# A change to a kernel

A Trainium2 kernel in raw Bass. Each change is traced through the code before it is run; then its result is given, and at the end why.

## The inputs

From the reference program:

~~~python
kernel_name = 'mk_seq_postln_d1_jaxref_r8_7a7bdb'
~~~

The reference program's inputs, by name, type and shape:

~~~text
L0_attn_x: float32 [4, 1024, 128]
L0_attn_time_decay: float32 [128]
L0_attn_time_first: float32 [128]
L0_attn_time_mix_k: float32 [1, 1, 128]
L0_attn_time_mix_v: float32 [1, 1, 128]
L0_attn_time_mix_r: float32 [1, 1, 128]
L0_attn_W_key: float32 [128, 128]
L0_attn_W_value: float32 [128, 128]
L0_attn_W_receptance: float32 [128, 128]
L0_attn_W_output: float32 [128, 128]
L0_ffn_centroids: float32 [8, 128]
L0_ffn_routing_bias: float32 [8]
L0_ffn_Wfc_r: float32 [8, 512, 128]
L0_ffn_Wproj_r: float32 [8, 128, 512]
L0_ffn_Wfc_sh: float32 [2, 512, 128]
L0_ffn_Wproj_sh: float32 [2, 128, 512]
~~~

## The kernel

This version passes the check below. Parts that the changes do not touch are left out, as marked.

~~~python
from contextlib import ExitStack
import numpy as np
import concourse.bass as bass
from concourse import mybir
ALU = mybir.AluOpType
ACT = mybir.ActivationFunctionType
AX_X = mybir.AxisListType.X
F32 = mybir.dt.float32
F16 = mybir.dt.float16
I32 = mybir.dt.int32
U32 = mybir.dt.uint32
P = 128
B, T, C = 4, 1024, 128
TOKENS = B * T
CH = 512
TILES = CH // P
CHUNKS = TOKENS // CH
HALVES = T // CH
NT = TOKENS // P
E = 8
NS = 2
TOP_K = 2
FF = 512
FC = FF // P
SF = NS * FC
UT = 256
UH = UT // P
CAP = TOKENS + UT
ROW = 2 * C + 2
DUMP = E * CAP
UNITS = (TOP_K * TOKENS + E * (UT - 1)) // UT
RING = 4
BODY = 2 * RING
assert (UNITS + 1) % BODY == 0
EXPERT_BITS = E.bit_length() - 1
EPS = 1e-5
RSQRT_LINKS = 8
SW = 64.0
SX = 64.0
SH = 16.0
K_ID, K_I8, K_EB, K_EN, K_IU, K_END = np.cumsum([0, P, TILES * E, E, E, UNITS]).tolist()
class Chunk:
    def __init__(self, half, par):
        self.half, self.par, self.n = half, par, half * 2 + par
class Unit:
    def __init__(self, g, j):
        self.g, self.j = g, j
        self.n = g * BODY + (j - 1)
        self.buf = (j - 1) % RING
        self.turn = g * (BODY // RING) + (j - 1) // RING
        self.first = isinstance(g, int) and self.n < RING
    def back(self, k):
        return Unit(self.g, self.j - k)
FIRST_UNITS = [Unit(0, j) for j in range(1, BODY)]
LAST_UNIT = Unit((UNITS + 1) // BODY - 1, BODY - 1)
PASSES = (UNITS + 1) // BODY
LAST0, LAST1 = (Chunk(CHUNKS // 2 - 1, i) for i in range(2))
def build(nc, xT, w_att, vecs, w_sh, w_rt, cent, bias, kf, kh, kid, out):
    ctx = ExitStack()
    with ctx:
        def sb(name, shape, dt=F32):
            return ctx.enter_context(nc.sbuf_tensor(name, shape, dt))
        def sem(name):
            return ctx.enter_context(nc.semaphore(name))
        sorted_x = nc.dram_tensor("sorted_x", (DUMP + UT, ROW), F16, kind="Internal").ap()
        routed_y = nc.dram_tensor("routed_y", (TOKENS * TOP_K, C), F32, kind="Internal").ap()
# ... lines 67 to 73 left out
        before = half_consts[:, P:2 * P]
# ... lines 75 to 93 left out
        expd = sb("expd", [P, 2, 2, CH])
# ... lines 95 to 177 left out
        ps = ctx.enter_context(nc.psum_tensor("ps", [P, 8, 512], F32))
        K, V, R, ATT = (ps[:, i, :] for i in range(4))
        HID = [hid[i // 2][:, i % 2 * CH:(i % 2 + 1) * CH] for i in range(4)]
        TR = ps[:, 4, :].bitcast(F16).rearrange("p (s n) -> p s n", s=2)
        FCB = [ps[:, 5 + i, :] for i in range(2)]
        Y = ps[:, 7, :]
        LOGIT = ps[:, 3, 0:TILES * E]
        RANK = ps[:, 2, 64:64 + TILES * E]
        TOTAL = ps[:, 2, 128:128 + E]
        FCU = [ps[:, 2 * i:2 * i + 2, :].rearrange("p b n -> p (b n)") for i in range(2)]
        TRU = [ps[:, 4 + i, 0:UT].bitcast(F16).rearrange("p (s n) -> p s n", s=2) for i in range(2)]
        YU = [ps[:, 6 + i, 0:UH * C] for i in range(2)]
# ... lines 190 to 205 left out
        o_done, p_done, q_done = sem("o_done"), sem("p_done"), sem("q_done")
        diff_done = sem("diff_done")
        relu_done = sem("relu_done")
        first_relu = sem("first_relu")
        exp_state = sem("exp_state")
        exp_out = sem("exp_out")
# ... lines 212 to 215 left out
        aq_done = sem("aq_done")
# ... lines 217 to 293 left out
        def _(sp):
            def load_chunk(c):
                first = isinstance(c.half, int) and c.half == 0
                if not first:
                    sp.wait_ge(att_ready, c.n - 1)
                src = xT[:, bass.ds(c.half, 1), c.par * CH:c.par * CH + CH + 1]
                sp.dma_start(xt[c.par][:, :], src.rearrange("p a n -> p (a n)")).then_inc(xt_in[c.par], 16)
                if not first:
                    sp.wait_ge(w_low, c.n - 1)
                sp.dma_start(stage[c.par][:, :],
                             w_rt[bass.ds(c.n, 1), :, :].rearrange("a p n -> (a p) n")).then_inc(stage_in[c.par], 16)
# ... lines 305 to 324 left out
            def load_unit(u):
                r = sp.value_load(unit_row[0:1, bass.ds(u.n, 1)], min_val=0, max_val=DUMP)
                if not u.first:
                    sp.wait_ge(u_turned, u.n - RING + 1)
                    sp.wait_ge(u_ids, u.n - RING + 1)
                sp.dma_start(xs[u.buf][:, :, :],
                             sorted_x[bass.ds(r, UT), :].rearrange("(j p) w -> p j w", p=P)).then_inc(xs_in[u.buf], 16)
# ... lines 332 to 344 left out
            for n in range(CHUNKS):
                if n < CHUNKS - 2:
                    sp.wait_ge(fin_done, (n + 1) * TILES)
                elif n == CHUNKS - 2:
                    sp.wait_ge(fin_done, (n + 1) * TILES - 1)
                    sp.wait_ge(fin_last, 1)
# ... lines 351 to 357 left out
            def mix_x(c, i, bank, ready):
                nc.tensor.matmul(bank, att_w[:, i, 0, :], xt[c.par][:, 1:CH + 1], start=True, stop=False)
                nc.tensor.matmul(bank, att_w[:, i, 1, :], xt[c.par][:, 0:CH], start=False, stop=True).then_inc(ready, 1)
            def turn(c):
                pe.wait_ge(rows_done, c.n * 2 + 2)
                for s in range(2):
                    for t in range(TILES):
                        mm = nc.tensor.transpose(TR[:, s, t * P:(t + 1) * P], rows[c.par][:, t, s * C:(s + 1) * C], ident_h)
                mm.then_inc(turned, 1)
            def route(c):
                pe.wait_ge(x1t_done, c.n + 1)
                for t in range(TILES):
                    for i, (s, w) in enumerate(((0, 0), (0, 1), (1, 0))):
                        mm = nc.tensor.matmul(LOGIT[:, t * E:(t + 1) * E], x1t[c.par][:, s, t * P:(t + 1) * P], cent_w[:, w, :],
                                              start=(t == 0 and i == 0), stop=(i == 2), skip_group_check=True)
                mm.then_inc(logit_ready, 1)
            def rank(c):
                pe.wait_ge(chosen_done, c.n + 1)
                for t in range(TILES):
                    for s in range(t + 1):
                        nc.tensor.matmul(RANK[:, t * E:(t + 1) * E], before if s == t else ones_h, chosen[:, s * E:(s + 1) * E],
                                         start=(t == 0), stop=(s == t), skip_group_check=True)
                for s in range(TILES):
                    mm = nc.tensor.matmul(TOTAL, ones_h, chosen[:, s * E:(s + 1) * E], start=False, stop=(s == TILES - 1),
                                          skip_group_check=True)
                mm.then_inc(rank_ready, 1)
            def shared_fc(c, f):
                n = c.n * SF + f
                if not (isinstance(n, int) and n < 2):
                    pe.wait_ge(hid_done, n - 1)
                for i, (w, s) in enumerate(((0, 0), (0, 1), (1, 0))):
                    mm = nc.tensor.matmul(FCB[f % 2], sh_w[:, w, f * P:(f + 1) * P], x1t[c.par][:, s, :],
                                          start=(i == 0), stop=(i == 2))
                mm.then_inc(fc_ready, 1)
            def shared_proj(c, f):
                if f == 0 and not (isinstance(c.n, int) and c.n == 0):
                    pe.wait_ge(base_done, c.n)
                pe.wait_ge(hid_done, c.n * SF + f + 1)
                for t in range(TILES):
                    mm = nc.tensor.matmul(Y[:, t * C:(t + 1) * C], HID[f % 4][:, t * P:(t + 1) * P], sh_raw[:, 1, f * P:(f + 1) * P],
                                          start=(f == 0 and t == 0), stop=(f == SF - 1), skip_group_check=True)
                mm.then_inc(proj_done, 1)
            def attend_out(c):
                for t in range(TILES):
                    if t % (TILES // 2) == 0:
                        pe.wait_ge(gated_done, c.n * 2 + t // (TILES // 2) + 1)
                    o = ATT[:, t * P:(t + 1) * P]
                    nc.tensor.matmul(o, gated[:, t * P:(t + 1) * P], att_raw[:, 3, :], start=(t == 0), stop=False, skip_group_check=True)
                    mm = nc.tensor.matmul(o, xt[c.par][:, 1 + t * P:1 + (t + 1) * P], ident, start=False, stop=True,
                                          skip_group_check=True)
                mm.then_inc(att_ready, 1)
# ... lines 409 to 434 left out
            def mix_k(c):
                pe.wait_ge(xt_in[c.par], c.half * 16 + 16)
                if not (isinstance(c.n, int) and c.n == 0):
                    pe.wait_ge(diff_done, c.n * 2)
                mix_x(c, 0, K, k_ready)
# ... lines 440 to 456 left out
            def unit_turn(u):
                pe.wait_ge(xs_in[u.buf], (u.turn + 1) * 16)
                if not (isinstance(u.n, int) and u.n < 2):
                    pe.wait_ge(u_xt, u.n - 1)
                for s in range(2):
                    for k in range(UH):
                        mm = nc.tensor.transpose(TRU[u.buf % 2][:, s, k * P:(k + 1) * P], xs[u.buf][:, k, s * C:(s + 1) * C], ident_h)
                mm.then_inc(u_turned, 1)
            def experts_of(n):
                words = nc.values_load_multi_w_load_instructions(
                    codes[0:1, bass.ds(n, 1), :].rearrange("p a n -> p (a n)"), engines=[mybir.EngineType.PE],
                    min_val=0, max_val=E ** (RING + 1) - 1)[1]
                return [(words[0] >> (EXPERT_BITS * i)) & (E - 1) for i in range(RING + 1)] + \
                       [(words[1] >> (EXPERT_BITS * i)) & (E - 1) for i in range(1, RING + 1)]
            def expert_weights(e, s, layer):
                return rt_w[:, bass.ds(e, 1), s, layer * FF:(layer + 1) * FF].rearrange("p a n -> p (a n)")
            def unit_fc(u, e):
                b = u.buf % 2
                w = [expert_weights(e, s, 0) for s in range(2)]
                pe.wait_ge(u_xt, u.n + 1)
                for f in range(FC):
                    if f % 2 == 0 and not (isinstance(u.n, int) and u.n < 2):
                        pe.wait_ge(u_hid, u.n * 2 - 3 + f // 2)
                    for i, (a, s) in enumerate(((0, 0), (0, 1), (1, 0))):
                        mm = nc.tensor.matmul(FCU[b][:, f * UT:(f + 1) * UT], w[a][:, f * P:(f + 1) * P], x1t[b][:, s, 0:UT],
                                              start=(f % 2 == 0 and i == 0), stop=(i == 2), skip_group_check=True)
                    if f % 2 == 1:
                        mm.then_inc(u_fc, 1)
# ... lines 485 to 523 left out
            def relus(c, s):
                act.wait_ge(diff_done, c.n * 2 + 2)
                nc.scalar.activation(relu[:, s, :, :], diff[:, :, :], ACT.Relu, scale=1.0 - 2.0 * s).then_inc(relu_done, 1)
            def first_relus(d):
                act.wait_ge(diff_done, d + 1)
                nc.scalar.activation(relu[:, 0, d, :], diff[:, d, :], ACT.Relu).then_inc(first_relu, 1)
                nc.scalar.activation(relu[:, 1, d, :], diff[:, d, :], ACT.Relu, scale=-1.0).then_inc(relu_done, 1)
                act.wait_ge(first_relu, d + 1)
                act.wait_ge(relu_done, d + 1)
            def exps_state():
                nc.scalar.activation(expd[:, :, 0, :], relu[:, :, 0, :], ACT.Exp, scale=-1.0).then_inc(exp_state, 1)
            def exps_out():
                nc.scalar.activation(expd[:, :, 1, :], relu[:, :, 1, :], ACT.Exp, scale=-1.0).then_inc(exp_out, 1)
            def gates(c):
                act.wait_ge(r_ready, c.n + 1)
                nc.scalar.activation(exp_r[:, :], R, ACT.Exp, scale=-1.0).then_inc(gate_done, 1)
            def high_weights(c):
                act.wait_ge(stage_in[c.par], c.half * 16 + 16)
                nc.scalar.activation(rt_w[:, bass.ds(c.n, 1), 0, :].rearrange("p a n -> p (a n)"), stage[c.par][:, :],
                                     ACT.Copy, scale=SW).then_inc(w_high, 1)
            def scaled_weights(c):
                nc.scalar.activation(stage[c.par][:, :], stage[c.par][:, :], ACT.Copy, scale=SW).then_inc(w_scaled, 1)
            def normalise(c):
                act.wait_ge(norm_done, c.n * 2 + 2)
                for t in range(TILES):
                    nc.scalar.activation(x1[c.par][:, t, :], ATT[:, t * P:(t + 1) * P], ACT.Identity,
                                         bias=shift[:, t:t + 1], scale=rstd[:, t:t + 1]).then_inc(x1_done, 1)
            def copy_turned(c):
                act.wait_ge(turned, c.n + 1)
                nc.scalar.activation(x1t[c.par][:, :, :], TR, ACT.Copy).then_inc(x1t_done, 1)
            def squash(c):
                act.wait_ge(logits_done, c.n * 2 + 2)
                nc.scalar.activation(exps_l[:, :, :], logits[:, :, :], ACT.Exp, scale=-1.0).then_inc(expl_done, 1)
            def shared_gelu(c, f):
                n = c.n * SF + f
                act.wait_ge(fc_ready, n + 1)
                if not (isinstance(n, int) and n < 4):
                    act.wait_ge(proj_done, n - 3)
                nc.scalar.activation(HID[f % 4], FCB[f % 2], ACT.Gelu, scale=1.0 / (SW * SX)).then_inc(hid_done, 1)
# ... lines 563 to 609 left out
            def unit_xt(u):
                act.wait_ge(u_turned, u.n + 1)
                if not (isinstance(u.n, int) and u.n < 2):
                    act.wait_ge(u_fc, u.n * 2 - 2)
                nc.scalar.activation(x1t[u.buf % 2][:, :, 0:UT], TRU[u.buf % 2], ACT.Copy).then_inc(u_xt, 1)
            def unit_gelu(u):
                b = u.buf % 2
                for h in range(2):
                    part = slice(h * 2 * UT, (h + 1) * 2 * UT)
                    act.wait_ge(u_fc, u.n * 2 + 1 + h)
                    if not (isinstance(u.n, int) and u.n < 2):
                        act.wait_ge(u_hidl, u.n * 2 - 3 + h)
                    nc.scalar.activation(hid[b][:, part], FCU[b][:, part], ACT.Gelu, scale=1.0 / (SW * SX)).then_inc(u_hid, 1)
            def unit_y(u):
                act.wait_ge(u_y, u.n + 1)
                if not u.first:
                    act.wait_ge(y_out[u.buf], u.turn * (16 * UH))
                nc.scalar.activation(ys[u.buf][:, :, :], YU[u.buf % 2], ACT.Copy, scale=1.0 / (SW * SH)).then_inc(u_ys, 1)
# ... lines 628 to 644 left out
            def roots(n):
                act.wait_ge(f_var, n + 1)
                nc.scalar.activation(root[:, :], var_e[:, :], ACT.Sqrt).then_inc(f_root, 1)
            def finish(n, i):
                act.wait_ge(f_norm, n * 2 + 2)
                k = n * 2 + i
                if k >= 4:
                    act.wait_ge(stored[k % 4], k // 4 * 16)
                for t in range(TILES - 1 if k == CHUNKS - 2 else TILES):
                    j = i * TILES + t
                    nc.scalar.activation(fin[k % 4][:, t, :], total[n][:, j, :], ACT.Identity,
                                         bias=f_shift[n % 2][:, j:j + 1], scale=f_rstd[n % 2][:, j:j + 1]).then_inc(fin_done, 1)
            roots(0)
            for n in range(CHUNKS // 2):
                finish(n, 0)
                if n < CHUNKS // 2 - 1:
                    finish(n, 1)
                    roots(n + 1)
        @block.vector
        def _(dve):
            v = nc.vector
            def per_tile(x):
                return x.rearrange("p (t e) -> p t e", e=E)
            def scan_max(c):
                S = state[c.par]
                if c.par == 1:
                    dve.wait_ge(o_done, c.n)
                    v.tensor_copy(S[:, 0, 0:1], state[0][:, 0, CH:CH + 1]).then_inc(carried, 1)
                    dve.wait_ge(carried, c.half + 1)
                dve.wait_ge(k_ready, c.n + 1)
                v.tensor_tensor_scan(S[:, 0, 1:CH + 1], w_row[:, :], K, S[:, 0, 0:1], ALU.add, ALU.max).then_inc(o_done, 1)
                dve.wait_ge(o_done, c.n + 1)
                v.scalar_tensor_tensor(out=diff[:, 0, :], in0=S[:, 0, 0:CH], scalar=neg_w[:, 0:1], in1=K,
                                       op0=ALU.add, op1=ALU.subtract).then_inc(diff_done, 1)
                v.scalar_tensor_tensor(out=diff[:, 1, :], in0=K, scalar=vec[:, 1:2], in1=S[:, 0, 0:CH],
                                       op0=ALU.add, op1=ALU.subtract).then_inc(diff_done, 1)
            def values_state(c):
                dve.wait_ge(v_ready, c.n + 1)
                dve.wait_ge(exp_state, c.n + 1)
                v.tensor_tensor(b2v[:, :], V, expd[:, 0, 0, :], ALU.mult).then_inc(b2v_done, 1)
            def values_out(c):
                dve.wait_ge(exp_out, c.n + 1)
                v.tensor_tensor(bv[:, :], V, expd[:, 1, 1, :], ALU.mult).then_inc(bv_done, 1)
            def scan_p(c):
                S = state[c.par]
                if c.par == 1:
                    dve.wait_ge(q_done, c.n)
                    v.tensor_copy(S[:, 1:3, 0:1], state[0][:, 1:3, CH:CH + 1]).then_inc(sums_carried, 1)
                    dve.wait_ge(sums_carried, c.half + 1)
                dve.wait_ge(b2v_done, c.n + 1)
                v.tensor_tensor_scan(S[:, 1, 1:CH + 1], expd[:, 1, 0, :], b2v[:, :], S[:, 1, 0:1], ALU.mult, ALU.add).then_inc(p_done, 1)
            def scan_q(c):
                S = state[c.par]
                v.tensor_tensor_scan(S[:, 2, 1:CH + 1], expd[:, 1, 0, :], expd[:, 0, 0, :], S[:, 2, 0:1], ALU.mult, ALU.add).then_inc(q_done, 1)
            def old_part(c):
                dve.wait_ge(q_done, c.n + 1)
                v.tensor_tensor(aq[:, :], state[c.par][:, 2, 0:CH], expd[:, 0, 1, :], ALU.mult).then_inc(aq_done, 1)
            def denominators(c):
                dve.wait_ge(aq_done, c.n + 1)
                v.tensor_tensor(den[:, :], aq[:, :], expd[:, 1, 1, :], ALU.add).then_inc(den_done, 1)
            def join(c):
                dve.wait_ge(gate_done, c.n + 1)
                dve.wait_ge(den_done, c.n + 1)
                v.scalar_tensor_tensor(out=both[:, :], in0=exp_r[:, :], scalar=1.0, in1=den[:, :],
                                       op0=ALU.add, op1=ALU.mult).then_inc(both_done, 1)
            def gated_out(c, q):
                dve.wait_ge(both_done, c.n + 1)
                for i in range(2):
                    half = slice(i * CH // 2, (i + 1) * CH // 2)
                    v.reciprocal(inverse[:, half], both[:, half]).then_inc(inverse_done, 1)
                    if i == 0:
                        dve.wait_ge(num_done, c.n + 1)
                    elif q is not None:
                        choose_max(q)
                    dve.wait_ge(inverse_done, c.n * 2 + i + 1)
                    v.tensor_tensor(gated[:, half], num[:, half], inverse[:, half], ALU.mult).then_inc(gated_done, 1)
            def moments(n, w, eps, bst_s, mv_s, var_s):
                dve.wait_ge(bst_s, n * w + w)
                v.tensor_tensor(ln_d[:, 0:w], bst[:, 0:w, 1], bst[:, 0:w, 4], ALU.subtract).then_inc(mv_s, 1)
                v.tensor_tensor(ln_s[:, 0:w], bst[:, 0:w, 2], bst[:, 0:w, 5], ALU.add).then_inc(mv_s, 1)
                v.tensor_tensor(ln_m[:, 0:w], bst[:, 0:w, 1], bst[:, 0:w, 4], ALU.add).then_inc(mv_s, 1)
                dve.wait_ge(mv_s, n * 5 + 1)
                v.tensor_tensor(ln_q[:, 0:w], ln_d[:, 0:w], ln_d[:, 0:w], ALU.mult).then_inc(mv_s, 1)
                dve.wait_ge(mv_s, n * 5 + 2)
                v.tensor_scalar(ln_e[:, 0:w], ln_s[:, 0:w], 1.0 / C, eps, ALU.mult, ALU.add).then_inc(mv_s, 1)
                dve.wait_ge(mv_s, n * 5 + 5)
                v.scalar_tensor_tensor(out=var_e[:, 0:w], in0=ln_q[:, 0:w], scalar=0.25, in1=ln_e[:, 0:w],
                                       op0=ALU.mult, op1=ALU.add).then_inc(var_s, 1)
            def rsqrt(c, rs_s, norm_s, between):
                done = [0]
                def link(ins):
                    ins.then_inc(rs_s, 1)
                    if done[0] < len(between):
                        between[done[0]]()
                    done[0] += 1
                    dve.wait_ge(rs_s, c.n * RSQRT_LINKS + done[0])
                dve.wait_ge(var_done, c.n + 1)
                link(v.tensor_scalar(root[:, 0:TILES].bitcast(I32), var_e[:, 0:TILES].bitcast(I32), -0.5, float(0x5f3759df),
                                     ALU.mult, ALU.add))
                y, var, square, part = (x[:, 0:TILES] for x in (root, var_e, rs_a, rs_b))
                link(v.tensor_tensor(square, y, y, ALU.mult))
                link(v.scalar_tensor_tensor(out=part, in0=square, scalar=-0.5, in1=var, op0=ALU.mult, op1=ALU.mult))
                link(v.scalar_tensor_tensor(out=y, in0=part, scalar=1.5, in1=y, op0=ALU.add, op1=ALU.mult))
                link(v.tensor_tensor(square, y, y, ALU.mult))
                link(v.tensor_tensor(part, square, var, ALU.mult))
                link(v.tensor_scalar(square, part, 0.375, -1.25, ALU.mult, ALU.add))
                link(v.tensor_tensor(square, square, part, ALU.mult))
                last = v.scalar_tensor_tensor(out=rstd[:, 0:TILES], in0=square, scalar=1.875, in1=y, op0=ALU.add, op1=ALU.mult)
                last.then_inc(norm_s, 1)
                dve.wait_ge(norm_s, c.n * 2 + 1)
                v.scalar_tensor_tensor(out=shift[:, 0:TILES], in0=ln_m[:, 0:TILES], scalar=-0.5, in1=rstd[:, 0:TILES],
                                       op0=ALU.mult, op1=ALU.mult).then_inc(norm_s, 1)
            def norm_stats(c):
                dve.wait_ge(att_ready, c.n + 1)
                for t in range(TILES):
                    v.bn_stats(bst[:, t, :], ATT[:, t * P:(t + 1) * P]).then_inc(bst_done, 1)
                moments(c.n, TILES, EPS, bst_done, mv_done, var_done)
            def split_rows(c):
                for i in range(2):
                    half = slice(i * TILES // 2, (i + 1) * TILES // 2)
                    x = x1[c.par][:, half, :]
                    dve.wait_ge(x1_done, c.n * TILES + half.stop)
                    if i == 0 and not (isinstance(c.half, int) and c.half == 0):
                        dve.wait_ge(scattered[c.par], c.half * (TILES * TOP_K * 16))
                    v.tensor_scalar(rows[c.par][:, half, 0:C], x, SX, None, ALU.mult).then_inc(high_done, 1)
                    dve.wait_ge(high_done, c.n * 2 + i + 1)
                    v.scalar_tensor_tensor(out=rows[c.par][:, half, C:2 * C], in0=x, scalar=SX, in1=rows[c.par][:, half, 0:C],
                                           op0=ALU.mult, op1=ALU.subtract).then_inc(rows_done, 1)
            def take_logits(c):
                dve.wait_ge(logit_ready, c.n + 1)
                v.tensor_scalar(logits[:, 0, :], LOGIT, 1.0 / (SW * SX), None, ALU.mult).then_inc(logits_done, 1)
                v.scalar_tensor_tensor(out=logits[:, 1, :], in0=LOGIT, scalar=1.0 / (SW * SX), in1=bias_row[:, :],
                                       op0=ALU.mult, op1=ALU.add).then_inc(logits_done, 1)
            def choose(c):
                dve.wait_ge(expl_done, c.n + 1)
                v.tensor_scalar(exps_1[:, :, :], exps_l[:, :, :], 1.0, None, ALU.add).then_inc(exp1_done, 1)
                dve.wait_ge(exp1_done, c.n + 1)
                v.reciprocal(scores[:, :, :], exps_1[:, :, :]).then_inc(scores_done, 1)
                dve.wait_ge(scores_done, c.n + 1)
            def choose_max(c):
                for t in range(TILES):
                    v.max(top[:, t, :], scores[:, 1, t * E:(t + 1) * E]).then_inc(top_done, 1)
                dve.wait_ge(top_done, c.n * TILES + TILES)
            def choose_index(c):
                for t in range(TILES):
                    v.max_index(top_i[:, t, :], top[:, t, :], scores[:, 1, t * E:(t + 1) * E]).then_inc(topi_done, 1)
            def top_floats(c):
                dve.wait_ge(topi_done, c.n * TILES + TILES)
                v.tensor_copy(top_f[:, :, :].rearrange("p k t -> p t k"), top_i[:, :, 0:TOP_K]).then_inc(topf_done, 1)
            def one_hots(c):
                dve.wait_ge(topf_done, c.n + 1)
                for k in range(TOP_K):
                    v.tensor_tensor(per_tile(hot[:, k, :]), per_tile(iota8),
                                    top_f[:, k, :].unsqueeze(2).to_broadcast([P, TILES, E]), ALU.is_equal).then_inc(hot_done, 1)
            def either(c):
                dve.wait_ge(hot_done, c.n * 2 + 2)
                v.tensor_tensor(chosen[:, :], hot[:, 0, :], hot[:, 1, :], ALU.add).then_inc(chosen_done, 1)
            def gaps(c):
                v.tensor_tensor(hot_s[:, :, :], hot[:, :, :],
                                scores[:, 0:1, :].to_broadcast([P, TOP_K, TILES * E]), ALU.mult).then_inc(hots_done, 1)
                dve.wait_ge(hots_done, c.n + 1)
                v.tensor_reduce(got[:, :, :], hot_s[:, :, :].rearrange("p k (t e) -> p k t e", e=E), AX_X, ALU.add).then_inc(got_done, 1)
                dve.wait_ge(got_done, c.n + 1)
                v.tensor_tensor(gap[:, bass.ds(c.n * TILES, TILES)], got[:, 0, :], got[:, 1, :], ALU.subtract).then_inc(gap_done, 1)
            def slot_steps(c):
                def add_taken():
                    dve.wait_ge(rank_ready, c.n + 1)
                    if not (isinstance(c.n, int) and c.n == 0):
                        dve.wait_ge(taken_done, c.n)
                    v.tensor_tensor(per_tile(slot_e[:, :]), per_tile(RANK), taken[:, :].unsqueeze(1).to_broadcast([P, TILES, E]),
                                    ALU.add).then_inc(slote_done, 1)
                def take():
                    dve.wait_ge(slote_done, c.n + 1)
                    v.tensor_tensor(taken[:, :], TOTAL, taken[:, :], ALU.add).then_inc(taken_done, 1)
                def pick():
                    v.tensor_tensor(hot_r[:, :, :], hot[:, :, :],
                                    slot_e[:, :].unsqueeze(1).to_broadcast([P, TOP_K, TILES * E]), ALU.mult).then_inc(hotr_done, 1)
                def reduce():
                    dve.wait_ge(hotr_done, c.n + 1)
                    v.tensor_reduce(slot_f[:, :, :], hot_r[:, :, :].rearrange("p k (t e) -> p k t e", e=E), AX_X, ALU.add).then_inc(slotf_done, 1)
                def to_int():
                    dve.wait_ge(slotf_done, c.n + 1)
                    v.tensor_copy(slot[c.par][:, :, :], slot_f[:, :, :]).then_inc(slot_done, 1)
                return [add_taken, take, pick, reduce, to_int]
            def add_shared(c):
                dve.wait_ge(proj_done, c.n * SF + SF)
                v.scalar_tensor_tensor(out=base[:, bass.ds(c.n * TILES, TILES), :], in0=Y.rearrange("p (t d) -> p t d", d=C),
                                       scalar=0.5, in1=x1[c.par][:, :, :],
                                       op0=ALU.mult, op1=ALU.add).then_inc(base_done, 1)
            def step(c, q, n):
                if n is not None and q is not None:
                    dve.wait_ge(relu_done, n.n * 2)
                    scan_max(n)
                if c is not None:
                    values_state(c)
                if c is not None and q is not None:
                    values_out(c)
                if q is not None:
                    take_logits(q)
                if c is not None:
                    scan_p(c)
                if q is not None:
                    choose(q)
                if c is not None:
                    scan_q(c)
                if c is not None and q is None:
                    values_out(c)
                if q is not None and c is None:
                    choose_max(q)
                if c is not None:
                    old_part(c)
                    denominators(c)
                    join(c)
                    gated_out(c, q)
                if q is not None:
                    choose_index(q)
                    top_floats(q)
                    one_hots(q)
                    either(q)
                if n is not None and q is None:
                    scan_max(n)
                steps = slot_steps(q) if q is not None else []
                if c is not None:
                    norm_stats(c)
                    rsqrt(c, rs_step, norm_done, steps)
                else:
                    for s in steps:
                        s()
                if q is None:
                    low_shared()
                if q is not None:
                    gaps(q)
                if c is not None:
                    split_rows(c)
                if q is not None and c is None:
                    units_table()
                if q is not None:
                    add_shared(q)
            def low_shared():
                v.scalar_tensor_tensor(out=sh_w[:, 1, :], in0=sh_raw[:, 0, :], scalar=SW, in1=sh_w[:, 0, :],
                                       op0=ALU.mult, op1=ALU.subtract).then_inc(prep, 1)
            def units_table():
                tab = [0]
                def link(ins):
                    ins.then_inc(table, 1)
                    tab[0] += 1
                    dve.wait_ge(table, tab[0])
                dve.wait_ge(taken_done, CHUNKS)
                v.tensor_copy(end_row[:, :], taken[:, :]).then_inc(ends_ready, 1)
                dve.wait_ge(scattered[0], CHUNKS // 2 * (TILES * TOP_K * 16))
                v.tensor_copy(rows[0][:, :, 0:2 * C], rows[1][:, :, 0:2 * C]).then_inc(copy_done, 1)
                link(v.tensor_tensor(cnt_f[:, :], taken[:, :], consts[:, K_EN:K_EN + E], ALU.add))
                link(v.tensor_copy(cnt_i[:, :], cnt_f[:, :]))
                link(v.tensor_scalar(tile_i[:, :], cnt_i[:, :], UT.bit_length() - 1, None, ALU.logical_shift_right))
                link(v.tensor_copy(tile_f[:, :], tile_i[:, :]))
                link(v.tensor_tensor_scan(cum[:, :], ones8[:, :], tile_f[:, :], 0.0, ALU.mult, ALU.add))
                cum_b = cum[:, :].unsqueeze(1).to_broadcast([P, UNITS, E])
                link(v.tensor_tensor(past[:, :, :], iota_u.unsqueeze(2).to_broadcast([P, UNITS, E]), cum_b, ALU.is_ge))
                link(v.tensor_reduce(unit_e[:, :], past[:, :, :], AX_X, ALU.add))
                link(v.tensor_tensor(past_c[:, :, :], past[:, :, :], cum_b, ALU.mult))
                link(v.tensor_reduce(unit_s[:, :], past_c[:, :, :], AX_X, ALU.max))
                link(v.tensor_tensor(unit_j[:, :], iota_u, unit_s[:, :], ALU.subtract))
                link(v.tensor_scalar(unit_r[:, :], unit_e[:, :], float(CAP), None, ALU.mult))
                link(v.scalar_tensor_tensor(out=unit_r2[:, :], in0=unit_j[:, :], scalar=float(UT), in1=unit_r[:, :],
                                            op0=ALU.mult, op1=ALU.add))
                link(v.tensor_scalar(unit_row[:, :], unit_r2[:, :], float(DUMP), None, ALU.min))
                link(v.memset(unit_w[:, UNITS:UNITS + 2 * RING], 0.0))
                link(v.tensor_scalar(unit_w[:, 0:UNITS], unit_e[:, :], float(E - 1), None, ALU.min))
                link(v.scalar_tensor_tensor(out=code2[:, :], in0=unit_w[:, 1:UNITS + 2 * RING - 1], scalar=float(E),
                                            in1=unit_w[:, 0:UNITS + 2 * RING - 2], op0=ALU.mult, op1=ALU.add))
                link(v.scalar_tensor_tensor(out=code4[:, :], in0=code2[:, 2:UNITS + RING + 2], scalar=float(E ** 2),
                                            in1=code2[:, 0:UNITS + RING], op0=ALU.mult, op1=ALU.add))
                link(v.scalar_tensor_tensor(out=codes[:, :, 0], in0=unit_w[:, RING:UNITS + RING], scalar=float(E ** RING),
                                            in1=code4[:, 0:UNITS], op0=ALU.mult, op1=ALU.add))
                v.scalar_tensor_tensor(out=codes[:, :, 1], in0=unit_w[:, 2 * RING:UNITS + 2 * RING], scalar=float(E ** RING),
                                       in1=code4[:, RING:UNITS + RING], op0=ALU.mult, op1=ALU.add).then_inc(table_ready, 1)
            count = [0]
            def counted(ins):
                ins.then_inc(prep, 1)
                count[0] += 1
            counted(v.memset(w_row[:, :], 0.0))
            counted(v.memset(state[0][:, 0, 0:1], -1e38))
            counted(v.memset(state[0][:, 1:3, 0:1], 0.0))
            counted(v.memset(ones8[:, :], 1.0))
            dve.wait_ge(att_in, 32)
            counted(v.tensor_scalar(one_minus[:, :], vec[:, 2:5], -1.0, 1.0, ALU.mult, ALU.add))
            dve.wait_ge(prep, count[0])
            for i in range(3):
                counted(v.tensor_scalar(att_w[:, i, 0, :], att_raw[:, i, :], vec[:, 2 + i:3 + i], None, ALU.mult))
                counted(v.tensor_scalar(att_w[:, i, 1, :], att_raw[:, i, :], one_minus[:, i:i + 1], None, ALU.mult))
                if i == 0:
                    assert count[0] == PREP_K
            assert count[0] == PREP_MIX
            dve.wait_ge(decay_done, 1)
            counted(v.tensor_scalar(neg_w[:, :], decay[:, :], -1.0, None, ALU.mult))
            dve.wait_ge(prep, count[0])
            counted(v.tensor_scalar(w_row[:, :], w_row[:, :], neg_w[:, 0:1], None, ALU.add))
            dve.wait_ge(prep, count[0])
            scan_max(Chunk(0, 0))
            dve.wait_ge(consts_in, 48)
            dve.wait_ge(shared_in, 48)
            counted(v.tensor_copy(taken[:, :], consts[:, K_EB:K_EB + E]))
            counted(v.tensor_scalar(cent_w[:, 0, :], cent_raw[:, :], SW, None, ALU.mult))
            counted(v.tensor_scalar(sh_w[:, 0, :], sh_raw[:, 0, :], SW, None, ALU.mult))
            dve.wait_ge(prep, count[0])
            counted(v.scalar_tensor_tensor(out=cent_w[:, 1, :], in0=cent_raw[:, :], scalar=SW, in1=cent_w[:, 0, :],
                                           op0=ALU.mult, op1=ALU.subtract))
            assert count[0] == PREP_ALL - 1, count[0]
            step(Chunk(0, 0), None, Chunk(0, 1))
            step(Chunk(0, 1), Chunk(0, 0), Chunk(1, 0))
            with dve.Fori(1, CHUNKS // 2 - 1) as h:
                step(Chunk(h, 0), Chunk(h - 1, 1), Chunk(h, 1))
                step(Chunk(h, 1), Chunk(h, 0), Chunk(h + 1, 0))
            step(LAST0, Chunk(CHUNKS // 2 - 2, 1), LAST1)
            step(LAST1, LAST0, None)
            step(None, LAST1, None)
            dve.wait_ge(gapt_done, 1)
            v.tensor_scalar(gap_1[:, :], gap_e[:, :], 1.0, None, ALU.add).then_inc(mix_step, 1)
            dve.wait_ge(mix_step, 1)
            v.reciprocal(gap_r[:, :], gap_1[:, :]).then_inc(mix_step, 1)
            dve.wait_ge(mix_step, 2)
            v.tensor_scalar(mix[:, 0, :], gap_r[:, :], 0.5, None, ALU.mult).then_inc(mix_done, 1)
            v.tensor_scalar(mix[:, 1, :], gap_r[:, :], -0.5, 0.5, ALU.mult, ALU.add).then_inc(mix_done, 1)
            def unit_split(u):
                b = u.buf % 2
                for h in range(2):
                    part = slice(h * 2 * UT, (h + 1) * 2 * UT)
                    dve.wait_ge(u_hid, u.n * 2 + 1 + h)
                    if h == 0 and not (isinstance(u.n, int) and u.n < 2):
                        dve.wait_ge(u_y, u.n - 1)
                    v.tensor_scalar(hid_h[b][:, part], hid[b][:, part], SH, None, ALU.mult).then_inc(u_hidh, 1)
                    dve.wait_ge(u_hidh, u.n * 2 + 1 + h)
                    v.scalar_tensor_tensor(out=hid_l[b][:, part], in0=hid[b][:, part], scalar=SH, in1=hid_h[b][:, part],
                                           op0=ALU.mult, op1=ALU.subtract).then_inc(u_hidl, 1)
            for u in FIRST_UNITS:
                unit_split(u)
            with dve.Fori(1, PASSES) as g:
                for j in range(BODY):
                    unit_split(Unit(g, j))
            def first_result(t):
                v.scalar_tensor_tensor(out=acc[0][:, t, :], in0=yl[:, t, 0:C], scalar=mix[:, 0, t:t + 1], in1=base[:, t, :],
                                       op0=ALU.mult, op1=ALU.add).then_inc(acc_0, 1)
            def second_result(k, t):
                j = k * TILES + t
                v.scalar_tensor_tensor(out=total[k // 2][:, k % 2 * TILES + t, :], in0=yl[:, j, C:2 * C], scalar=mix[:, 1, j:j + 1],
                                       in1=acc[k % 4][:, t, :], op0=ALU.mult, op1=ALU.add).then_inc(total_done, 1)
            def chunk_stats(k):
                dve.wait_ge(total_done, (k + 1) * TILES)
                for t in range(TILES):
                    j = k % 2 * TILES + t
                    v.bn_stats(bst[:, j, :], total[k // 2][:, j, :]).then_inc(f_bst, 1)
            def norm_steps(n):
                def guess():
                    dve.wait_ge(f_root, n + 1)
                    v.reciprocal(rs_y[:, :], root[:, :]).then_inc(f_rs, 1)
                def half_square():
                    dve.wait_ge(f_rs, n * 3 + 1)
                    v.scalar_tensor_tensor(out=rs_a[:, :], in0=rs_y[:, :], scalar=-0.5, in1=rs_y[:, :],
                                           op0=ALU.mult, op1=ALU.mult).then_inc(f_rs, 1)
                def times_var():
                    dve.wait_ge(f_rs, n * 3 + 2)
                    v.tensor_tensor(rs_b[:, :], rs_a[:, :], var_e[:, :], ALU.mult).then_inc(f_rs, 1)
                def newton():
                    dve.wait_ge(f_rs, n * 3 + 3)
                    if n > 1:
                        dve.wait_ge(fin_done, (n - 1) * 2 * TILES)
                    v.scalar_tensor_tensor(out=f_rstd[n % 2][:, :], in0=rs_b[:, :], scalar=1.5, in1=rs_y[:, :],
                                           op0=ALU.add, op1=ALU.mult).then_inc(f_norm, 1)
                def shifts():
                    dve.wait_ge(f_norm, n * 2 + 1)
                    v.scalar_tensor_tensor(out=f_shift[n % 2][:, :], in0=ln_m[:, :], scalar=-0.5, in1=f_rstd[n % 2][:, :],
                                           op0=ALU.mult, op1=ALU.mult).then_inc(f_norm, 1)
                return [guess, half_square, times_var, newton, shifts]
            dve.wait_ge(mix_done, 2)
            dve.wait_ge(yl_in[0], 16)
            for t in range(TILES):
                first_result(t)
            for n in range(CHUNKS // 2):
                steps = norm_steps(n - 1) if n > 0 else []
                for k in (2 * n, 2 * n + 1):
                    if k == 0:
                        dve.wait_ge(acc_0, TILES)
                    else:
                        dve.wait_ge(acc_done, k)
                    for t in range(TILES):
                        second_result(k, t)
                        if k % 2 == 0 and t < len(steps):
                            steps[t]()
                    if k % 2 == 0:
                        for step_left in steps[TILES:]:
                            step_left()
                    chunk_stats(k)
                moments(n, 2 * TILES, EPS / 4, f_bst, f_mv, f_var)
            n = CHUNKS // 2 - 1
            for last_step in norm_steps(n):
                last_step()
            dve.wait_ge(f_norm, n * 2 + 2)
            for i in range(2):
                dve.wait_ge(stored[2 + i], 16)
            for j in range(TILES - 1, 2 * TILES):
                k = n * 2 + j // TILES
                v.tensor_scalar(fin[k % 4][:, j % TILES, :], total[n][:, j, :], f_rstd[n % 2][:, j:j + 1], f_shift[n % 2][:, j:j + 1],
                                ALU.mult, ALU.add).then_inc(fin_last, 1)
        @block.gpsimd
        def _(pool):
            g_ = nc.gpsimd
            def hold_wait(i):
                g_.tensor_tensor(waiter[:, i, :], no_ids[:, :], no_ids[:, :], ALU.add)
            def numerator_a(c):
                pool.wait_ge(p_done, c.n + 1)
                pool.wait_ge(exp_out, c.n + 1)
                g_.tensor_tensor(ap_[:, :], expd[:, 0, 1, :], state[c.par][:, 1, 0:CH], ALU.mult).then_inc(ap_done, 1)
            def numerator_b(c):
                pool.wait_ge(ap_done, c.n + 1)
                pool.wait_ge(bv_done, c.n + 1)
                g_.tensor_tensor(num[:, :], ap_[:, :], bv[:, :], ALU.add).then_inc(num_done, 1)
            def low_weights(c):
                high, low = (rt_w[:, bass.ds(c.n, 1), s, :].rearrange("p a n -> p (a n)") for s in range(2))
                pool.wait_ge(w_high, c.n + 1)
                pool.wait_ge(w_scaled, c.n + 1)
                hold_wait(0)
                g_.tensor_tensor(low, stage[c.par][:, :], high, ALU.subtract).then_inc(w_low, 1)
            def result_rows(c, k, src):
                if k == 0:
                    pool.wait_ge(rows_done, c.n * 2 + 2)
                    pool.wait_ge(slot_done, c.n + 1)
                    if not (isinstance(c.half, int) and c.half == 0):
                        pool.wait_ge(scattered[c.par], c.half * (TILES * TOP_K * 16))
                elif src == c.par:
                    pool.wait_ge(scattered[c.par], c.half * (TILES * TOP_K * 16) + TILES * 16)
                else:
# ... lines 1076 to 1079 left out
            def scatter(c, k, src):
                for t in range(TILES):
                    g_.indirect_dma_start(sorted_x, bass.IndirectOffsetOnAxis(ap=slot[c.par][:, k, t:t + 1].bitcast(U32), axis=0),
                                          rows[src][:, t, :], None).then_inc(scattered[c.par], 16)
            def step(c, q):
                if c is not None:
                    numerator_a(c)
                    numerator_b(c)
                    low_weights(c)
                if q is not None:
                    for k in range(TOP_K):
                        src = 0 if c is None and k == 1 else q.par
                        result_rows(q, k, src)
                        hold_wait(0)
                        scatter(q, k, src)
# ... lines 1095 to 1105 left out
            def unit_ids(u):
                pool.wait_ge(xs_in[u.buf], (u.turn + 1) * 16)
                if not u.first:
                    pool.wait_ge(y_out[u.buf], u.turn * (16 * UH))
                g_.tensor_tensor(unit_id[u.buf][:, :], xs[u.buf][:, :, 2 * C:ROW].bitcast(I32).rearrange("p k a -> p (k a)"),
                                 no_ids[:, :], ALU.add).then_inc(u_ids, 1)
            def put_results(u):
                for k in range(UH):
                    g_.indirect_dma_start(routed_y, bass.IndirectOffsetOnAxis(ap=unit_id[u.buf][:, k:k + 1].bitcast(U32), axis=0),
                                          ys[u.buf][:, k, :], None, bounds_check=TOKENS * TOP_K - 1,
                                          oob_is_err=False).then_inc(y_out[u.buf], 16)
            def ids_and_put(u):
                pool.wait_ge(u_ids, u.n)
                pool.wait_ge(u_ys, u.n)
                unit_ids(u)
                put_results(u.back(1))
# ... lines 1122 to 1130 left out
            def first_results(n):
                tiles = slice(n * TILES, (n + 1) * TILES)
                pool.wait_ge(yl_in[n], 16)
                if n >= 3:
                    pool.wait_ge(acc_done, n - 2)
                g_.tensor_tensor(weighted[n % 2][:, :, :], yl[:, tiles, 0:C], mix[:, 0, tiles].unsqueeze(2).to_broadcast([P, TILES, C]),
                                 ALU.mult).then_inc(weighted_done, 1)
                pool.wait_ge(weighted_done, n)
                if n >= 4:
                    pool.wait_ge(total_done, (n - 3) * TILES)
                g_.tensor_tensor(acc[n % 4][:, :, :], weighted[n % 2][:, :, :], base[:, tiles, :], ALU.add).then_inc(acc_done, 1)
# ... lines 1142 to 1144 left out
PREP_K, PREP_MIX, PREP_ALL = 7, 11, 18
def kernel(**inputs):
# ... lines 1147 to 1156 left out
    def layers(fc, proj):
        n = fc.shape[0]
        one = fc.transpose(0, 2, 1)
        two = proj.reshape(n, C, FC, P).transpose(0, 3, 2, 1).reshape(n, P, FF)
        return _np.stack([one, two], axis=2)
# ... lines 1162 to 1167 left out
    kf[:, K_I8:K_I8 + TILES * E] = _np.tile(_np.arange(E), TILES)
# ... lines 1169 to 1176 left out
    for name, arr in dict(xT=xT, w_att=w_att, vecs=vecs, w_sh=w_sh, w_rt=w_rt, cent=cent, bias=bias, kf=kf, kh=kh, kid=kid).items():
        arr = _np.ascontiguousarray(arr)
        arrays[f"in_{name}"] = arr
        args.append(nc.dram_tensor(f"in_{name}", arr.shape, _mybir.dt.from_np(arr.dtype), kind="ExternalInput").ap())
    args.append(nc.dram_tensor("out_0", (B, T, C), _mybir.dt.float32, kind="ExternalOutput").ap())
# ... lines 1182 to 1185 left out
~~~

## The check

Each version is built for the chip and then run in the instruction-level simulator with its race detector on. The run must end, and the outputs must be finite and agree with the reference within bounds. A version can fail by a data race, a semaphore race, a deadlock, NaN or inf, wrong values, a read of memory that it has not written, or a refusal by the build. The simulator fills memory that was never written with NaN and refuses most reads of bytes that still belong to an earlier tile.

## Change 1, to the kernel above

~~~diff
--- before.py
+++ after.py
@@ -842,20 +842,19 @@
                 if q is not None:
                     take_logits(q)
                 if c is not None:
-                    scan_p(c)
+                    scan_q(c)
                 if q is not None:
                     choose(q)
                 if c is not None:
-                    scan_q(c)
-                if c is not None and q is None:
-                    values_out(c)
-                if q is not None and c is None:
-                    choose_max(q)
-                if c is not None:
                     old_part(c)
+                    scan_p(c)
+                    if q is None:
+                        values_out(c)
                     denominators(c)
                     join(c)
                     gated_out(c, q)
+                elif q is not None:
+                    choose_max(q)
                 if q is not None:
                     choose_index(q)
                     top_floats(q)
~~~

### Trace

1. The single hunk is in the DVE `step(c, q, n)`.
   - `scan_q(c)` takes the place of `scan_p(c)` after `take_logits`. It touches `state[par][:, 2, :]`, `expd` and `q_done`.
   - `old_part(c)` (`aq`, `aq_done`) follows `choose(q)` directly.
   - `scan_p(c)` (`state[par][:, 1, :]`, the carry copy, `sums_carried`, `p_done`) moves after `old_part`.
   - `values_out(c)` for `q is None` (`bv`, `bv_done`) moves after `scan_p`.
   - `choose_max(q)` for `c is None` becomes an `elif`.

2. Does the `elif` alter when `choose_max` runs? It runs for `q` set and `c` None, as before, in `step(None, LAST1, None)`. `scores_done` is waited in `choose` and `choose_index` comes later. The condition is equivalent.

3. Does `scan_q` lose the wait on its `expd` inputs? It reads `expd[:, 1, 0, :]` and `expd[:, 0, 0, :]`. `values_state(c)` still precedes it with `dve.wait_ge(exp_state, c.n + 1)`, and `exps_state` writes both planes. The inputs are ready.

4. Could the new order hang in chunk 0 (c.n = 0, par 0, q None)?
   - `scan_q` raises `q_done` to 1, and `old_part` waits for 1.
   - `scan_p` waits `b2v_done` 1, raised by `values_state`, then raises `p_done` to 1.
   - `values_out` waits `exp_out` 1 and raises `bv_done`.
   - Pool's `numerator_a` waits `p_done` 1 and `exp_out` 1; `numerator_b` waits `ap_done` and `bv_done`; `gated_out` waits `num_done` 1.

   DVE reaches all of these before it blocks on `num_done`. The ACT call order is left out, so the gate ahead of `exps_out` is not visible; no cycle shows in the printed lines.

5. What initial value does `scan_q` use in chunk 0? `S[:, 2, 0:1]` of `state[0]` is set by `counted(v.memset(state[0][:, 1:3, 0:1], 0.0))`, with prep waits afterwards. It is 0.0, so `state[0][:, 2, 1:513]` is finite.

6. And in chunk 1 (half 0, par 1, n = 1), from `step(Chunk(0, 1), Chunk(0, 0), Chunk(1, 0))`? `S = state[1]`. `scan_q` has no carry code; it passes `S[:, 2, 0:1]` as its initial value. The writer of that column is inside `scan_p`: `v.tensor_copy(S[:, 1:3, 0:1], state[0][:, 1:3, CH:CH + 1]).then_inc(sums_carried, 1)`, followed by `dve.wait_ge(sums_carried, c.half + 1)`. Previously that copy and wait came ahead of `scan_q`; now both come after `scan_q` and `old_part`. The printed memsets cover only `state[0]`, and the chunk 1 scans write `[:, 0, ...]` plus columns 1 to 512 of planes 1 and 2. Column 0 of plane 2 in `state[1]` therefore has no printed writer before this read.

7. What does the read produce? Memory never written is NaN in the simulator. The scan is `state * expd[:, 1, 0, i] + expd[:, 0, 0, i]` with `ALU.mult, ALU.add`, so a NaN start would spread to all 512 columns on every partition if the run were not stopped at this read. `old_part` would then multiply columns 0 to 511 into `aq`, `denominators` would add to give NaN `den`, and `join`, `reciprocal` and `gated` would follow. Chunk 1 output is NaN unless the run stops earlier.

8. Would a later odd chunk be right? For c.n = 3, column 0 of `state[1]` plane 2 holds the late copy from chunk 1, a carry from another sequence. That would be wrong even if finite. The last odd chunk, 7, uses the carry of chunk 5 in the same way.

9. Can a race come earlier than chunk 1's `scan_q`? `scan_p(c)` now reads `expd[:, 1, 0, :]` after `q_done`. If ACT gates its next `exps_state` by `q_done`, an overwrite could overlap; that gate is left out. For chunk 0 the following `relus` waits on `diff_done` from `scan_max(Chunk(0, 1))`, which DVE issues after `gated_out`, whose `num_done` wait implies `p_done` 1. So chunk 0 is covered. With n and q both set, `scan_max(n)` opens the step, so such an overlap is first possible between `scan_p(1)` and `exps_state` of chunk 2, later than `scan_q(1)` in DVE order.

10. Is the late copy itself unordered? It waits `q_done >= 1`, and `old_part` already waited `q_done >= 2`, so `scan_q(1)` is finished when the copy writes. `old_part` reads column 0 just before the copy writes it, on the same engine with no `aq_done` wait between.

11. Weighing: the read of the unset initial value in chunk 1 happens on every schedule and precedes the possible `expd` race. The tool's visible mark for such bytes is NaN, so NaN in the chunk 1 denominators is forecast, with a report naming the unwritten read as the near alternative.

Verdict before the run: it produces NaN or inf (chance of passing: 2 in 100).

### Result

The version failed with a data race.

~~~text
RaceCondition: Single-core race (core 0)
READ(expd) without proper synchronization with prior op WRITE(expd) which is Activation instruction #7, but this READ is only synchronized with Activation instructions through #4.
Prior Instruction I-3833 : ACT Activation wait:S[relu_done]>=2 out=[dt.float32@expd_set+512:[[2048, 128], [1024, 2], [1, 512]]] in=[dt.float32@relu_set+512:[[2048, 128], [1024, 2], [1, 512]], 0, -1, 0] func=ActivationFunctionType.Exp  update:S[exp_out]++1
Current Instruction I-4577 : DVE TensorTensor wait:S[q_done]>=1 out=[dt.float32@aq_set:[[512, 128], [1, 512]]] in=[dt.float32@state0_set+1026:[[1539, 128], [1, 512]], dt.float32@expd_set+512:[[2048, 128], [1, 512]]] op=AluOpType.mult  update:S[aq_done]++1
~~~

## Trying a fix

Instruction I-4577 is chunk 0's `old_part`: it reads `expd[:, 0, 1, :]` after only `q_done` >= 1. I-3833, Activation #7, is `exps_out`, which writes that plane and raises `exp_out`; `aq` reads it with synchronization only through #4. With `q` None, `values_out` used to supply the `exp_out` wait before `old_part`; the change moved it behind. The wait belongs in `old_part`, so the new order stays.

Step 6 found the same slip in `scan_q`, whose carry stayed in `scan_p`; the copy must move. Also, `q_done` used to imply both scans. The copy waits on `q_done`, and likely a left-out gate on `exps_state` does. Exchanging the two signals restores it: the first scan raises `p_done` for `old_part`, the second `q_done` for Pool.

~~~diff
--- before.py
+++ after.py
@@ -688,15 +688,16 @@
             def scan_p(c):
                 S = state[c.par]
+                dve.wait_ge(b2v_done, c.n + 1)
+                v.tensor_tensor_scan(S[:, 1, 1:CH + 1], expd[:, 1, 0, :], b2v[:, :], S[:, 1, 0:1], ALU.mult, ALU.add).then_inc(q_done, 1)
+            def scan_q(c):
+                S = state[c.par]
                 if c.par == 1:
                     dve.wait_ge(q_done, c.n)
                     v.tensor_copy(S[:, 1:3, 0:1], state[0][:, 1:3, CH:CH + 1]).then_inc(sums_carried, 1)
                     dve.wait_ge(sums_carried, c.half + 1)
-                dve.wait_ge(b2v_done, c.n + 1)
-                v.tensor_tensor_scan(S[:, 1, 1:CH + 1], expd[:, 1, 0, :], b2v[:, :], S[:, 1, 0:1], ALU.mult, ALU.add).then_inc(p_done, 1)
-            def scan_q(c):
-                S = state[c.par]
-                v.tensor_tensor_scan(S[:, 2, 1:CH + 1], expd[:, 1, 0, :], expd[:, 0, 0, :], S[:, 2, 0:1], ALU.mult, ALU.add).then_inc(q_done, 1)
+                v.tensor_tensor_scan(S[:, 2, 1:CH + 1], expd[:, 1, 0, :], expd[:, 0, 0, :], S[:, 2, 0:1], ALU.mult, ALU.add).then_inc(p_done, 1)
             def old_part(c):
-                dve.wait_ge(q_done, c.n + 1)
+                dve.wait_ge(p_done, c.n + 1)
+                dve.wait_ge(exp_out, c.n + 1)
                 v.tensor_tensor(aq[:, :], state[c.par][:, 2, 0:CH], expd[:, 0, 1, :], ALU.mult).then_inc(aq_done, 1)
             def denominators(c):
@@ -1051,5 +1052,5 @@
                 g_.tensor_tensor(waiter[:, i, :], no_ids[:, :], no_ids[:, :], ALU.add)
             def numerator_a(c):
-                pool.wait_ge(p_done, c.n + 1)
+                pool.wait_ge(q_done, c.n + 1)
                 pool.wait_ge(exp_out, c.n + 1)
                 g_.tensor_tensor(ap_[:, :], expd[:, 0, 1, :], state[c.par][:, 1, 0:CH], ALU.mult).then_inc(ap_done, 1)
~~~

`old_part` now waits for both its inputs, and `scan_q` starts from the copied carry. Each signal still rises once per chunk, so all counts stay. `q_done` again implies that both scans have finished, for Pool, the copy and likely ACT. The risks are a left-out waiter on `p_done` that wants plane 1, and a left-out gate that makes `exps_out` of chunk 0 depend on the second scan. Both look unlikely. Chance of passing: 86 in 100.

The patched version passed the check.

The pass bears out the missing `exp_out` wait as the first fault. No run tested the moved copy or the exchanged signals alone, and the ACT gate on `q_done` is a guess at left-out lines. "after only `q_done` >= 1" is false: `values_state` had also waited `exp_state`. The patch cures the fault and keeps the new order, giving up chunk 0's overlap of `scan_p` with `exps_out`; it was not run on a chip.

## Why change 1 failed

The Trainium skill's page "Trainium Architecture — The Big Picture" gives the rule: engines run in parallel and synchronize only through semaphores, so a read of another engine's bytes needs a wait, its own or an earlier one, that can pass only after the write has finished. Before the change, the call order protected both inputs: `values_out(c)` stood ahead of `old_part(c)`, and the carry copy in `scan_p` ahead of `scan_q`. On a chip, DVE could read old bytes if it arrives first; timing may hide it (not run).

The trace in hindsight. Step 3 asked about `expd` inputs only for `scan_q` and never for `old_part`, which the diff also moved. Step 4 listed "`values_out` waits `exp_out` 1" in chunk 0, yet used it only to look for a hang. Step 9 then looked for an earlier race solely as an overwrite by the next `exps_state`. Its "So chunk 0 is covered" holds only for that overwrite; as an answer to its own question, whether a race can come earlier than chunk 1's `scan_q`, it is false.

Steps 6 and 7 name a second fault, met later in chunk 1. It stands by the printed lines, but no run showed it, since the race stopped the first run and the patched version makes the carry copy inside `scan_q`, ahead of the scan. Step 11's ranking, with the unwritten read ahead of any race, was wrong, because the race on `expd` in chunk 0 comes first.

To carry over. When calls on one engine are reordered, list for every moved reader which semaphore covers each operand, and check whether that wait, or the write that sets the operand, lived in a neighbouring call that now runs later, for each branch such as `q is None`.
